# A change to a kernel

A Trainium2 kernel in raw Bass for eight cores. Each change is traced through the code before it is run; then its result is given, and at the end why.

## The inputs

From the reference program:

~~~python
kernel_name = 'mk_prb_d1_jaxref_r8_709e4a'
_drawn_inputs = setup_inputs
def setup_inputs(seed: int=0):
    np.random.seed(seed)
    _w = jnp.asarray
    def _L0_attn_setup():
        import jax, jax.numpy as jnp
        import numpy as np
        B, S, D = (4, 256, 256)
        H, HD = (16, 128)
        key = jax.random.key(seed)
        ks = jax.random.split(key, 5)
        sd = 1.0 / np.sqrt(D)
        return {'hidden_states': jax.random.normal(ks[0], (B, S, D), dtype=jnp.float32), 'Wq': jax.random.uniform(ks[1], (D, H * HD), jnp.float32, -sd, sd), 'Wk': jax.random.uniform(ks[2], (D, H * HD), jnp.float32, -sd, sd), 'Wv': jax.random.uniform(ks[3], (D, H * HD), jnp.float32, -sd, sd), 'Wo': jax.random.uniform(ks[4], (H * HD, D), jnp.float32, -sd, sd)}
    _L0_attn_in = _L0_attn_setup()
    def _L0_ffn_setup():
        import jax, jax.numpy as jnp
        import numpy as np
        HID = 256
        INTER = 1024
        NEXP = 8
        TOPK = 2
        EPS = 1e-05
        def _mock_fused_moe(x, selected_experts, routing_weights, expert_weight):
            y = jnp.einsum('bsh,hd->bsd', x, expert_weight)
            scale = routing_weights.sum(axis=-1, keepdims=True)
            return y * scale
        key = jax.random.key(seed)
        ks = jax.random.split(key, 6)
        s = lambda fan_in: 1.0 / np.sqrt(fan_in)
        return {'hidden_states': jax.random.normal(ks[0], (4, 512, HID), dtype=jnp.float32), 'gate_w': jax.random.uniform(ks[1], (HID, NEXP), jnp.float32, -s(HID), s(HID)), 'up_w': jax.random.uniform(ks[2], (HID, INTER), jnp.float32, -s(HID), s(HID)), 'down_w': jax.random.uniform(ks[3], (INTER, HID), jnp.float32, -s(INTER), s(INTER)), 'expert_weight': jax.random.normal(ks[4], (HID, HID), dtype=jnp.float32), 'ln_gamma': jnp.ones((HID,), jnp.float32), 'ln_beta': jnp.zeros((HID,), jnp.float32)}
    _L0_ffn_in = _L0_ffn_setup()
    _d = {'L0_attn_hidden_states': _L0_attn_in['hidden_states'], 'L0_attn_Wq': _L0_attn_in['Wq'], 'L0_attn_Wk': _L0_attn_in['Wk'], 'L0_attn_Wv': _L0_attn_in['Wv'], 'L0_attn_Wo': _L0_attn_in['Wo'], 'L0_ffn_gate_w': _L0_ffn_in['gate_w'], 'L0_ffn_up_w': _L0_ffn_in['up_w'], 'L0_ffn_down_w': _L0_ffn_in['down_w'], 'L0_ffn_expert_weight': _L0_ffn_in['expert_weight'], 'L0_ffn_ln_gamma': _L0_ffn_in['ln_gamma'], 'L0_ffn_ln_beta': _L0_ffn_in['ln_beta']}
    _x0 = _d['L0_attn_hidden_states']
    _d['L0_attn_hidden_states'] = jax.random.normal(jax.random.fold_in(jax.random.key(seed), 1), (4, 1024, 256), dtype=_x0.dtype)
    del _x0
    return _d
def setup_inputs(seed=0):
    import zlib
    import numpy as np
    out = dict(_drawn_inputs(seed))
    spreads = {'L0_ffn_ln_gamma': (1.0, 0.2), 'L0_ffn_ln_beta': (0.0, 0.1)}
    factors = {}
    for name, (base, spread) in spreads.items():
        noise = np.random.default_rng([zlib.crc32(name.encode()), seed]).standard_normal(out[name].shape)
        drawn = base * np.exp(spread * noise) if base else spread * noise
        out[name] = jnp.asarray(drawn.astype(out[name].dtype))
    for name, factor in factors.items():
        out[name] = (out[name] * factor).astype(out[name].dtype)
    return out
~~~

## The kernel

This version passes the check below. Parts that the changes do not touch are left out, as marked.

~~~python
from contextlib import ExitStack
import numpy as np
import concourse.bass as bass
import concourse.mybir as mybir
F32 = mybir.dt.float32
F32R = mybir.dt.float32r
I32 = mybir.dt.int32
ALU = mybir.AluOpType
ACT = mybir.ActivationFunctionType
CORES = 8
B, S, D = 4, 1024, 256
HEADS, P = 16, 128
INTER, EXPERTS = 1024, 8
BLOCK = 64
OWN = S // 2
KT = D // P
NT = S // P
QT = OWN // P
IT = INTER // P
GW = D + EXPERTS
PAIRS = HEADS // 2
SCALE = float(P) ** -0.5
EPS = 1e-5
MASKED = 1e30
RSQRT_GUESS = float(0x5F3759DF)
BANK = 512
SC = [0, 2]
OUT_BANK = 6
LAST_BANK = 0
SMALL_BANK = 2
TAIL = NT - 2
GROUP = 32
GROUPS = P // GROUP
WARM_UP = 26
HOLD = ((2, 4), (4, 4), (5, 3), (6, 1), (7, 1), (8, 1), (9, 1), (10, 1), (11, 1), (12, 1))
POOL_LO = tuple(range(TAIL))
SLOTS = QT * (QT + 1) // 2
FFN_BY = 2
PART_QK, PART_V, PART_O = (0, 1), 2, 3
EG, UP, DOWN = 4, 5, 6
PROLOGUE = [
    ("split", 0, 0, "pool"), ("norm", 0, 0, None), ("scale", 0, 0, "dve"), ("split", 4, 0, "pool"), ("scale", 0, 2, "dve"),
    ("scale", 0, 1, "act"), ("scale", 0, 3, "dve"), ("xturn", 0, 0, 4), ("xturn", 0, 1, 1), ("xturn", 0, 2, 3), ("xturn", 0, 3, 5),
    ("split", 5, 0, "pool"), ("norm", 0, 1, None), ("warm", 0, 0, 2), ("expert", 0, 0, 1), ("split", 2, 0, "pool"), ("qk", 0, 2, 5),
    ("qk", 0, 0, 3), ("warm", 0, 1, 0), ("warm", 0, 2, 1), ("scale", 0, 7, "act"), ("scale", 0, 4, "act"), ("split", 5, 1, "pool"),
    ("scale", 0, 5, "dve"), ("scale", 0, 6, "dve"), ("expert", 0, 1, 6), ("expert", 0, 2, 7), ("expert", 0, 3, 5), ("xturn", 0, 4, 4),
    ("xturn", 0, 5, 1), ("warm", 0, 3, 1), ("up", 0, 0, 7), ("split", 5, 2, "dve"), ("split", 5, 3, "dve"), ("qk", 0, 1, 4),
    ("hid", 0, 0, None), ("up", 0, 1, 1), ("up", 0, 2, 3), ("up", 0, 3, 6), ("scores", 0, 0, None), ("hid", 0, 1, None),
    ("hid", 0, 2, None), ("v", 0, 0, 7), ("hid", 0, 3, None), ("up", 1, 0, 3), ("up", 1, 1, 4), ("split", 6, 0, "pool"),
    ("split", 1, 0, "pool"), ("weights", 1, 0, None), ("exp", 0, 0, None), ("scores", 0, 1, None), ("beta", 0, 0, None), ("v", 0, 1, 5),
    ("v", 0, 2, 7), ("flip", 0, 0, None), ("flip", 0, 1, None), ("exp", 0, 1, None), ("exp", 0, 2, None), ("v", 0, 3, 4),
    ("scores", 0, 2, None), ("exp", 0, 3, None), ("hid", 1, 0, None), ("scores", 0, 3, None), ("flip", 0, 2, None), ("flip", 0, 3, None),
    ("hid", 1, 1, None), ("down", 0, 0, 6), ("down", 0, 1, 7), ("up", 1, 2, 4), ("up", 1, 3, 3), ("hid", 1, 2, None), ("hid", 1, 3, None),
    ("qk", 1, 0, 5), ("qk", 1, 1, 6), ("qk", 1, 2, 4), ("qk", 2, 0, 1), ("qk", 2, 1, 3), ("weights", 1, 1, None), ("scores", 1, 0, None),
    ("scores", 1, 1, None), ("exp", 1, 0, None), ("down", 1, 2, 7), ("exp", 1, 1, None), ("scores", 1, 2, None), ("qk", 2, 2, 6),
    ("part", 0, 0, None), ("part", 0, 1, None), ("flip", 1, 0, None), ("scores", 1, 3, None), ("flip", 1, 1, None), ("exp", 1, 2, None),
    ("flip", 1, 2, None), ("exp", 1, 3, None), ("flip", 1, 3, None), ("down", 1, 3, 5), ("scores", 2, 0, None), ("part", 0, 2, None),
    ("scores", 2, 1, None), ("weights", 2, 0, None), ("pv", 0, 0, None), ("flip", 2, 0, None), ("exp", 2, 0, None), ("part", 0, 3, None),
    ("part", 0, 4, None), ("part", 0, 5, None), ("exp", 2, 1, None), ("flip", 2, 1, None), ("pv", 0, 1, None), ("pv", 0, 2, None),
    ("qk", 3, 0, 4), ("qk", 3, 1, 3), ("qk", 3, 2, 7), ("weights", 1, 2, None), ("scores", 2, 2, None), ("scores", 2, 3, None),
    ("pv", 0, 3, None), ("exp", 2, 2, None), ("flip", 2, 2, None), ("flip", 2, 3, None), ("exp", 2, 3, None), ("fin", 0, 0, None),
]
PERIOD = [
    ("pv", -1, 5, None), ("pv", -1, 6, None), ("out", -1, 0, None), ("v", 1, 0, 1), ("part", 0, 0, None),
    ("scores", 2, 0, None), ("part", 0, 1, None), ("part", 0, 2, None), ("exp", 2, 0, None), ("scores", 2, 1, None),
    ("v", 1, 1, 3), ("flip", 2, 0, None), ("weights", 4, 0, None), ("weights", 2, 2, None), ("qk", 3, 0, 4), ("exp", 2, 1, None), ("wo", -1, 0, 7),
    ("pv", 0, 0, None), ("part", 0, 3, None), ("scores", 2, 2, None), ("qk", 3, 1, 5), ("pv", 0, 1, None), ("flip", 2, 1, None),
    ("part", 0, 4, None), ("part", 0, 5, None), ("exp", 2, 2, None), ("scores", 2, 3, None), ("fin", 0, 0, None),
    ("pv", 0, 2, None), ("flip", 2, 2, None), ("qk", 3, 2, 4), ("pv", 0, 3, None), ("exp", 2, 3, None), ("flip", 2, 3, None),
    ("pv", 0, 4, None), ("wo", -1, 1, 7), ("weights", 0, 3, None), ("add", 0, 0, None),
]
EPILOGUE = [
# ... lines 73 to 86 left out
def all_steps():
# ... lines 88 to 90 left out
    for period in range(-6, HEADS + 3):
        for kind, ahead, i, bank in PERIOD:
# ... lines 93 to 97 left out
            elif kind == "fin":
                if n < QT // 2:
                    steps.append((kind, n, i, bank))
            elif kind == "add":
                if FFN_BY <= n < FFN_BY + QT:
                    steps.append((kind, n, n - FFN_BY, bank))
# ... lines 104 to 110 left out
STEPS = all_steps()
def layer_kernel(nc, x, x_own, w, up_w, down_w, eg_w, causal, gamma, beta, out):
    with ExitStack() as ctx:
        def sb(name, shape, dt=F32):
            return ctx.enter_context(nc.sbuf_tensor(name, shape, dt))
        def sem(name):
            return ctx.enter_context(nc.semaphore(name))
        xT_hi, xT_lo = (sb(f"xT_{h}", [P, KT, S], F32R) for h in ("hi", "lo"))
        xq_eg = sb("xq_eg_or_moved0", [P, 2 * KT * (OWN + GW)], F32R)
        xq_hi, xq_lo = (xq_eg[:, a:a + KT * OWN].rearrange("p (k n) -> p k n", k=KT) for a in (0, KT * OWN))
        eg_hi, eg_lo = (xq_eg[:, a:a + KT * GW].rearrange("p (k n) -> p k n", k=KT) for a in (2 * KT * OWN, 2 * KT * OWN + KT * GW))
        qk_hi, qk_lo = (sb(f"qk_{h}", [P, 2, OWN + S], F32R) for h in ("hi", "lo"))
        v0, v1 = sb("v0", [P, 2, NT * 2 * P], F32R), sb("v1_or_hidden", [P, 2, NT * 2 * P], F32R)
        v_hi, v_lo = ([v[:, h, :].rearrange("p (t c) -> p t c", t=NT) for v in (v0, v1)] for h in (0, 1))
        hid_hi, hid_lo = v1[:, 0, :], v1[:, 1, :]
        up_pt = sb("up_or_pT", [P, 4096], F32R)
        up_hi, up_lo = (up_pt[:, a:a + KT * INTER].rearrange("p (k n) -> p k n", k=KT) for a in (0, KT * INTER))
        pT_hi, pT_lo = (up_pt[:, a:a + 3 * OWN].rearrange("p (r n) -> p r n", r=3) for a in (0, 3 * OWN))
        oT_hi, oT_lo = up_pt[:, 6 * OWN:7 * OWN], up_pt[:, 7 * OWN:8 * OWN]
        v_tail = sb("v_tail_or_eg_raw", [P, 2, 2 * 2 * P])
        SEEN = (2 + 4 + 6 + 8) * P
        prob = sb("prob_or_up_raw", [P, SEEN])
        blocks0, blocks1 = sb("blocks0_or_down_raw", [P, SEEN]), sb("blocks1_or_relu", [P, SEEN])
        w_raw = sb("w_raw_or_others", [P, 4, 512])
        w_hi, w_lo = (sb(f"w_{h}", [P, 4, 512], F32R) for h in ("hi", "lo"))
        down = sb("down_or_moved1", [P, 2 * IT * D], F32R)
        down_hi, down_lo = (down[:, a:a + IT * D].rearrange("p (i n) -> p i n", i=IT) for a in (0, IT * D))
        blocks = [blocks0, blocks1]
        moved = [xq_eg[:, 0:SEEN].bitcast(F32), down[:, 0:SEEN].bitcast(F32)]
        last_tail = blocks1[:, 0:2 * P]
        last_sum = blocks1[:, 2 * P:2 * P + D]
        relu = blocks1[:, 0:4 * 512].rearrange("p (a b) -> p a b", a=4)
        up_raw = prob[:, 0:KT * INTER].rearrange("p (k n) -> p k n", k=KT)
        down_raw, eg_raw = blocks0[:, 0:IT * D], v_tail[:, :, :].rearrange("p a b -> p (a b)")[:, 0:KT * GW]
        acc_y = sb("acc_y", [P, NT, D])
        acc, y = acc_y[:, 0:QT, :], acc_y[:, QT:NT, :]
        raw = [w_raw[:, a, :] for a in (0, 2, 1, 3)]
        others = w_raw[:, 2:4, :].rearrange("p a (b d) -> p (a b) d", b=2)
        gb = sb("gamma_beta", [P, 2, D])
        ident = sb("ident", [P, P])
        mask = sb("mask", [P, S])
        stats = sb("stats", [P, NT, 6])
        moments = sb("moments", [P, NT, 2])
        rstd, shifted, halved, tmp, tmp2 = (sb(n, [P, NT]) for n in ("rstd", "shifted_variance", "negated_half_of_it", "tmp", "tmp2"))
        guess, offset = sb("guess", [P, NT]), sb("negated_mean_by_rstd", [P, NT])
        top8, top2 = sb("top8", [P, QT, 8]), sb("top2", [P, QT])
        neg_max, prob_sum, prob_rcp = (sb(n, [P, 4 * QT]) for n in ("neg_max", "prob_sum", "prob_rcp"))
        ps = ctx.enter_context(nc.psum_tensor("ps", [P, 8 * BANK], F32))
        def bank(b, lo=0, n=BANK):
            return ps[:, b * BANK + lo:b * BANK + lo + n]
        s_own, s_others = [sem(f"x_own_loaded{i}") for i in range(2)], sem("x_others_loaded")
        s_eg, s_downraw = sem("eg_loaded"), sem("down_loaded")
        s_upraw = [sem(f"up_loaded{i}") for i in range(2)]
        s_mask, s_gb, s_out = sem("mask_loaded"), sem("gamma_beta_loaded"), sem("out_stored")
        s_first = [sem(f"first_weights_loaded{i}") for i in range(4)]
        s_raw = [sem(f"weights_loaded{i}") for i in range(4)]
        s_whi = [sem(f"weights_hi{i}") for i in range(4)]
        s_wlo = [sem(f"weights_split{i}") for i in range(4)]
        s_pool, s_dve = sem("pool_chain"), sem("vector_chain")
        s_const = sem("constants_made")
        s_moments, s_rstd, s_offset = sem("moments_made"), sem("rstd_made"), sem("offset_made")
        s_eghi, s_eglo, s_uphi, s_uplo, s_dnhi, s_dnlo = (sem(n) for n in ("eg_hi", "eg_split", "up_hi", "up_split", "down_hi", "down_split"))
        s_uplo_pool = sem("up_split_by_pool")
        s_xn, s_xn_act, s_xt, s_xthi, s_xtlo, s_xq = (sem(n) for n in ("xn_made", "xn_made_by_act", "x_turned", "xT_hi_made", "xT_lo_made", "own_moved"))
        s_ex, s_exread = sem("expert_done"), sem("expert_read")
        s_up, s_relu, s_sq, s_hhi, s_hlo = (sem(n) for n in ("up_done", "relu_made", "square_made", "hid_hi_made", "hid_lo_made"))
        s_dn, s_y, s_yn, s_fin, s_beta = (sem(n) for n in ("down_done", "y_made", "y_scaled", "ffn_added", "beta_added"))
        s_qk, s_qkhi, s_qklo = (sem(n) for n in ("qk_done", "qk_hi_made", "qk_lo_made"))
        s_v, s_vhi, s_vlo, s_vtail = (sem(n) for n in ("v_done", "v_hi_made", "v_lo_made", "v_tail_made"))
        s_sc, s_max, s_exp, s_rcp = (sem(n) for n in ("scores_done", "max_made", "exp_made", "rcp_made"))
        s_flip, s_pthi, s_ptlo, s_pv = (sem(n) for n in ("blocks_turned", "pT_hi_made", "pT_lo_made", "pv_done"))
        s_moved = [sem("blocks_moved0"), sem("blocks_moved1")]
        s_turned, s_tail = sem("last_head_turned"), sem("last_head_tail_copied")
        s_ptlo_pool = sem("pT_lo_made_by_pool")
        s_othi, s_otlo = sem("oT_hi_made"), sem("oT_lo_made")
        s_wo, s_acc = sem("wo_done"), sem("acc_added")
        s_scaled, s_acc_pool = sem("last_sum_scaled"), sem("acc_added_by_pool")
        def sc_cols(i):
            return ps[:, SC[i % 2] * BANK:SC[i % 2] * BANK + 2 * P * (i + 1)]
        def prob_at(i):
            lo = P * i * (i + 1)
            return prob[:, lo:lo + 2 * P * (i + 1)]
        def slot_of(g, t):
            return (0, 3, 5, 6)[g] + t
        def blocks_of(n, gs, t):
            tiles = blocks[n % 2][:, :].rearrange("p (b t j) -> p t b j", t=SLOTS, j=GROUP)
            return tiles[:, slice(slot_of(gs[0], t), slot_of(gs[-1], t) + 1, max(1, slot_of(gs[-1], t) - slot_of(gs[0], t))), :, :]
        def moved_of(n, kt):
            g = kt // 2
            first = slot_of(g, g)
            tile = moved[n % 2].rearrange("p (r a t j) -> p r a t j", r=2, t=SLOTS, j=GROUP)[:, kt % 2, :, first:first + QT - g, :]
            return tile.rearrange("p a t j -> p t a j")
        def move(n, m):
            a, b = divmod(m, GROUPS)
            source = blocks[n % 2][GROUP * a:GROUP * (a + 1), :].rearrange("p (r b w) -> p r b w", r=2, b=GROUPS)
            target = moved[n % 2][GROUP * b:GROUP * (b + 1), :].rearrange("p (r a w) -> p r a w", r=2, a=GROUPS)
            return target[:, :, a, :], source[:, :, b, :]
        def qk_out(h, u, parts):
            if h == 0 and u < 2:
                return parts[:, 0, OWN:OWN + S].rearrange("p (u o j) -> p u o j", o=2, j=BLOCK)[:, :, u, :]
            at = (u + 1) % 3 * OWN
            return parts[:, h % 2, at:at + OWN]
        def qk_in(h, u, b):
            return bank(b).rearrange("p (u j) -> p u j", j=BLOCK) if h == 0 and u < 2 else bank(b)
        def up_half(t, h):
            return t.rearrange("p (k n) -> p k n", k=KT)[:, :, h * 4 * P:(h + 1) * 4 * P]
        def up_cols(t, i):
            return t[:, :, i * 2 * P:(i + 1) * 2 * P]
        def x_out(i, parts):
            if i < QT:
                return parts[0][:, :, i * P:(i + 1) * P].rearrange("p k (u j) -> p k u j", j=BLOCK)
            cols = slice((i - QT) * 4 * P, (i - QT + 1) * 4 * P)
            return parts[1][:, :, cols].rearrange("p k (u o j) -> p k u o j", o=2, j=BLOCK)[:, :, :, 1, :]
        def turned(i, b):
            tiles = 1 if i < QT else 2
            return bank(b, 0, tiles * KT * P).rearrange("p (k u j) -> p k u j", k=KT, j=BLOCK)
        def v_out(p, u, parts):
            return parts[p % 2][:, 2 * u:2 * u + 2, :].rearrange("p t c -> p (t c)")
        def parts(kt, lo):
            return [t[:, kt % 3, lo:OWN] for t in (pT_hi, pT_lo)]
        def by_slot(part):
            return part.rearrange("p (t a j) -> p t a j", a=GROUPS, j=GROUP)
        def lo_by_pool(n, kt):
            return kt in POOL_LO and n < HEADS - 2
        def lo_count(n, kt):
            return sum(lo_by_pool(h, k) == lo_by_pool(n, kt) for h in range(n + 1) for k in range(TAIL) if (h, k) <= (n, kt))
        def x_tile(t):
            return acc[:, t, :] if t < QT else others[:, t - QT, :]
        def xn_tile(t):
            return y[:, t, :] if t < QT else others[:, t - QT, :]
        def made_by(kind, n, i):
            where = next(step[3] for step in STEPS if step[:3] == (kind, n, i))
            before = STEPS[:[step[:3] for step in STEPS].index((kind, n, i)) + 1]
            return where, sum(step[0] == kind and step[1] == n and step[3] == where for step in before)
        def wait_moved(engine, n):
            engine.wait_ge(s_moved[n % 2], 16 * GROUPS * GROUPS * (n // 2 + 1))
        def qk_count(n, i):
            return 3 * n + ((2, 3, 1)[i] if n == 0 else i + 1)
        def out_piece(n, i):
            if n < HEADS - 1:
                return OUT_BANK, slice(0, OWN), TAIL
            return ((OUT_BANK, slice(0, OWN // 2), TAIL // 2), (LAST_BANK, slice(OWN // 2, OWN), TAIL))[i]
        def wo_tiles(n, i):
            return (i,) if n == HEADS - 1 else (2 * i, 2 * i + 1)
        def out_parts(n, cols):
            return [slice(a, a + P) for a in (2 * P, 3 * P)] if cols.start else [cols]
        def pv_count(n, kt):
            return (TAIL + 1) * n + kt + 1
        def deviations(engine, link, ts):
            r, t, u = rstd[:, ts], tmp[:, ts], tmp2[:, ts]
            def times_sum(dst, a, c, b):
                link(engine.tensor_scalar(u, a, c, None, ALU.add))
                return engine.tensor_tensor(dst, u, b, ALU.mult)
            engine.tensor_scalar(halved[:, ts], moments[:, ts, 1], EPS, -0.5, ALU.add, ALU.mult)
            link(engine.tensor_scalar(shifted[:, ts], moments[:, ts, 1], EPS, None, ALU.add))
            link(engine.tensor_scalar(r.bitcast(I32), shifted[:, ts].bitcast(I32), -0.5, RSQRT_GUESS, ALU.mult, ALU.add))
            link(engine.tensor_tensor(t, r, halved[:, ts], ALU.mult))
            link(engine.tensor_tensor(t, t, r, ALU.mult))
            engine.tensor_scalar(halved[:, ts], halved[:, ts], 1.5 ** 3, None, ALU.mult)
            link(times_sum(shifted[:, ts], t, 5.0 / 3.0, t))
            link(times_sum(r, shifted[:, ts], 1.25, r))
            link(engine.tensor_tensor(t, r, halved[:, ts], ALU.mult))
            link(engine.tensor_tensor(t, t, r, ALU.mult))
            return times_sum(r, t, 1.5 ** 2, r)
        def deviations_by_dve(dve, link, half):
            ts = slice(half * QT, half * QT + QT)
            h, t, s, u, again, made, var = (bank(SMALL_BANK, (7 * half + n) * NT, QT) for n in range(7))
            g, s2, r = guess[:, ts], tmp[:, ts], tmp2[:, ts]
            dve.tensor_scalar(h, moments[:, ts, 1], EPS, -0.5, ALU.add, ALU.mult)
            link(dve.tensor_scalar(var, moments[:, ts, 1], EPS, None, ALU.add))
            link(dve.tensor_scalar(g.bitcast(I32), var.bitcast(I32), -0.5, RSQRT_GUESS, ALU.mult, ALU.add))
            link(dve.tensor_tensor(t, h, g, ALU.mult))
            dve.tensor_tensor(s, t, g, ALU.mult)
            link(dve.tensor_tensor(s2, t, g, ALU.mult))
            link(dve.scalar_tensor_tensor(out=u, in0=s, scalar=5.0 / 3.0, in1=s2, op0=ALU.add, op1=ALU.mult))
            link(dve.scalar_tensor_tensor(out=r, in0=u, scalar=1.25, in1=g, op0=ALU.add, op1=ALU.mult))
            link(dve.scalar_tensor_tensor(out=again, in0=h, scalar=1.5 ** 3, in1=r, op0=ALU.mult, op1=ALU.mult))
            link(dve.tensor_tensor(u, again, r, ALU.mult))
            dve.scalar_tensor_tensor(out=made, in0=u, scalar=1.5 ** 2, in1=r, op0=ALU.add, op1=ALU.mult)
            dve.scalar_tensor_tensor(out=rstd[:, ts], in0=u, scalar=1.5 ** 2, in1=r, op0=ALU.add, op1=ALU.mult).then_inc(s_rstd, 1)
            dve.wait_ge(s_rstd, half + 1)
            dve.scalar_tensor_tensor(out=offset[:, ts], in0=made, scalar=-1.0, in1=moments[:, ts, 0], op0=ALU.mult, op1=ALU.mult).then_inc(s_offset, 1)
        block = ctx.enter_context(nc.Block())
        @block.sync
        def _(sp):
            for a in range(2):
                sp.dma_start(acc[:, 2 * a:2 * a + 2, :], x_own[:, 2 * a:2 * a + 2, :]).then_inc(s_own[a], 16)
            sp.dma_start(raw[0], w[0, 0]).then_inc(s_first[0], 16)
            sp.dma_start(eg_raw, eg_w).then_inc(s_eg, 16)
            for a in range(2):
                rest = x[BLOCK:P].rearrange("p (t a) d -> p a t d", a=2)[:, a]
                sp.dma_start(others[a * BLOCK:(a + 1) * BLOCK], rest).then_inc(s_others, 16)
            sp.dma_start(up_half(prob[:, 0:KT * INTER], 0), up_half(up_w, 0)).then_inc(s_upraw[0], 16)
            sp.dma_start(raw[PART_V], w[0, PART_V]).then_inc(s_first[PART_V], 16)
            sp.dma_start(up_half(prob[:, 0:KT * INTER], 1), up_half(up_w, 1)).then_inc(s_upraw[1], 16)
            sp.dma_start(mask[:, S - 2 * P:S], causal).then_inc(s_mask, 16)
            sp.wait_ge(s_upraw[1], 16)
            sp.wait_ge(s_xtlo, QT)
            for dst, src in ((xT_hi, xq_hi), (xT_lo, xq_lo)):
                for k in range(KT):
                    own = dst[:, k, :].rearrange("p (u o j) -> p u o j", o=2, j=BLOCK)[:, :, 0, :]
                    sp.dma_start(own.bitcast(F32), src[:, k, :].rearrange("p (u j) -> p u j", j=BLOCK).bitcast(F32)).then_inc(s_xq, 16)
            sp.wait_ge(s_xt, QT + 2)
            sp.dma_start(down_raw, down_w).then_inc(s_downraw, 16)
            sp.dma_start(raw[1], w[0, 1]).then_inc(s_first[1], 16)
            sp.dma_start(raw[PART_O], w[0, PART_O]).then_inc(s_first[PART_O], 16)
            sp.dma_start(gb[:, 0, :], gamma.rearrange("(a d) -> a d", a=1).broadcast_to([P, D])).then_inc(s_gb, 16)
            sp.dma_start(gb[:, 1, :], beta.rearrange("(a d) -> a d", a=1).broadcast_to([P, D])).then_inc(s_gb, 16)
            for n in range(HEADS - 1):
                sp.wait_ge(s_flip, 4 * n + 4)
                if n == 0:
                    sp.wait_ge(s_ex, QT)
                    sp.wait_ge(s_up, 8)
                    sp.wait_ge(s_qk, 3)
                    sp.wait_ge(s_xq, 16 * 2 * KT)
                elif n == 1:
                    sp.wait_ge(s_dn, QT)
                else:
                    sp.wait_ge(s_pv, pv_count(n - 2, TAIL))
                for m in range(GROUPS * GROUPS):
                    sp.dma_start(*move(n, m)).then_inc(s_moved[n % 2], 16)
            for i in range(1, QT):
                sp.wait_ge(s_acc, 2 * (HEADS - 1) + i)
                if i == 1:
                    sp.wait_ge(s_acc_pool, 1)
                tiles = slice(0, 2) if i == 1 else slice(i, i + 1)
                sp.dma_start(out[:, tiles, :], acc[:, tiles, :]).then_inc(s_out, 16)
            sp.wait_ge(s_out, (QT - 1) * 16)
        @block.gpsimd
        def _(pool):
            links = [0]
            def link(ins, _=None):
                links[0] += 1
                ins.then_inc(s_pool, 1)
                pool.wait_ge(s_pool, links[0])
            def split_low(p, part):
                pool.wait_ge(s_whi[part], p + 1)
                low(w_lo[:, part, :], raw[part], w_hi[:, part, :]).then_inc(s_wlo[part], 1)
                next_raw(p, part)
            def next_raw(p, part):
                if p + 1 < PAIRS:
                    pool.wait_ge(s_wlo[part], p + 1)
                    pool.dma_start(raw[part], w[p + 1, part]).then_inc(s_raw[part], 16)
            def low(dst, raw, high):
                return pool.tensor_tensor(dst, raw, high.bitcast(F32), ALU.subtract)
            link(pool.memset(ident[:, :], 0.0))
            pool.affine_select(out=ident[:, :], in_=ident[:, :], compare_op=ALU.not_equal, fill=1.0, base=0,
                               pattern=[[-1, P]], channel_multiplier=1).then_inc(s_const, 1)
            link(pool.memset(mask[:, 0:S - 2 * P], 0.0))
            eg_flat = [t[:, :, :].rearrange("p k n -> p (k n)") for t in (eg_hi, eg_lo)]
            down_flat = [t[:, :, :].rearrange("p i n -> p (i n)") for t in (down_hi, down_lo)]
            for kind, n, i, where in STEPS:
                if kind == "split":
                    if n in (*PART_QK, PART_V, PART_O):
                        if where == "pool":
# ... lines 366 to 370 left out
                    elif n == EG:
                        pool.wait_ge(s_xn, sum(step[0] == "scale" and step[2] < QT and step[3] == "dve" for step in STEPS))
                        pool.wait_ge(s_eghi, 1)
                        low(eg_flat[1], eg_raw, eg_flat[0]).then_inc(s_eglo, 1)
# ... lines 375 to 380 left out
                elif kind == "hid":
                    j, cols = 4 * n + i, slice(i * 512, (i + 1) * 512)
                    pool.wait_ge(s_hhi, j + 1)
                    low(hid_lo[:, cols], relu[:, 2 + j % 2, :], hid_hi[:, cols]).then_inc(s_hlo, 1)
# ... lines 385 to 391 left out
                elif kind == "fin" and n == QT // 2 - 1:
                    pool.wait_ge(s_moments, 3)
                    deviations(pool, link, slice(0, QT)).then_inc(s_rstd, 1)
                elif kind == "wo" and (n, i) == (HEADS - 1, 0):
                    pool.wait_ge(s_acc, 2 * n - 1)
                    pool.wait_ge(s_scaled, 1)
                    pool.tensor_tensor(acc[:, 0, :], acc[:, 0, :], last_sum, ALU.add).then_inc(s_acc_pool, 1)
                elif kind == "beta":
                    pool.wait_ge(s_gb, 32)
                    pool.wait_ge(s_xt, QT)
                    for t in range(QT):
                        pool.tensor_tensor(acc[:, t, :], acc[:, t, :], gb[:, 1, :], ALU.add).then_inc(s_beta, 1)
        @block.tensor
        def _(pe):
            free = {}
            def take(*banks):
                for b in banks:
                    if b in free:
                        pe.wait_ge(*free[b])
            def three(dst, w_parts, m_parts, first, final):
                for i, (a, c) in enumerate(((0, 1), (1, 0), (0, 0))):
                    mm = pe.matmul(dst, w_parts[a], m_parts[c], start=first and i == 0, stop=final and i == 2)
                return mm
            def half_x(k, o):
                return [t[:, k, :].rearrange("p (u o j) -> p u o j", o=2, j=BLOCK)[:, :, o, :] for t in (xT_hi, xT_lo)]
            pe.wait_ge(s_const, 1)
            for _ in range(WARM_UP):
                pe.transpose(bank(0, 0, P), ident[:, :], ident[:, :])
            for links, turnings in HOLD:
                pe.wait_ge(s_dve, links)
                for _ in range(turnings):
                    pe.transpose(bank(0, 0, P), ident[:, :], ident[:, :])
            for kind, n, i, where in STEPS:
# ... lines 425 to 427 left out
                elif kind == "xturn":
                    take(where)
                    tiles = (i,) if i < QT else (2 * i - QT, 2 * i - QT + 1)
                    for a, t in enumerate(tiles):
                        by, count = made_by("scale", 0, t)
                        pe.wait_ge(s_xn if by == "dve" else s_xn_act, count)
                        for k in range(KT):
# ... lines 435 to 453 left out
                elif kind == "v":
# ... lines 455 to 459 left out
                    for a in range(2):
                        t = 2 * i + a
                        for k in range(KT):
                            cols = slice(k * 2 * P, (k + 1) * 2 * P)
                            mm = three(bank(where, a * 2 * P, 2 * P), (xT_hi[:, k, t * P:(t + 1) * P], xT_lo[:, k, t * P:(t + 1) * P]),
                                       (w_hi[:, PART_V, cols], w_lo[:, PART_V, cols]), k == 0, k == KT - 1)
# ... lines 466 to 476 left out
                elif kind == "up":
                    take(where)
                    by, count = made_by("split", UP, i)
                    pe.wait_ge(s_uplo if by == "dve" else s_uplo_pool, count)
                    pe.wait_ge(s_xtlo, 2 * n + 2)
                    for a in range(2):
                        cols = slice((2 * i + a) * P, (2 * i + a + 1) * P)
                        for k in range(KT):
                            mm = three(bank(where, a * 2 * P, 2 * P), (up_hi[:, k, cols], up_lo[:, k, cols]),
# ... lines 486 to 499 left out
                elif kind == "scores":
                    pe.wait_ge(s_qklo, 3 * n + 3)
                    here = (SC[i % 2], SC[i % 2] + 1) if i >= 2 else (SC[i % 2],)
                    take(*here)
                    q = slice(i * P, (i + 1) * P)
                    width = 2 * P * (i + 1)
                    for lo in range(0, width, BANK):
                        hi = min(width, lo + BANK)
                        ks = slice(OWN + lo, OWN + hi)
                        mm = three(sc_cols(i)[:, lo:hi], (qk_hi[:, n % 2, q], qk_lo[:, n % 2, q]), (qk_hi[:, n % 2, ks], qk_lo[:, n % 2, ks]), True, True)
                    mm.then_inc(s_sc, 1)
# ... lines 511 to 524 left out
                elif kind == "pv":
                    h = slice((n % 2) * P, (n % 2 + 1) * P)
                    last = n == HEADS - 1
                    if i == 0:
# ... lines 529 to 554 left out
                elif kind == "wo":
# ... lines 556 to 561 left out
                    for a, t in enumerate(wo_tiles(n, i)):
                        cols = slice((n % 2) * D, (n % 2 + 1) * D)
                        mm = three(bank(where, a * D, D), (oT_hi[:, t * P:(t + 1) * P], oT_lo[:, t * P:(t + 1) * P]),
                                   (w_hi[:, PART_O, cols], w_lo[:, PART_O, cols]), True, True)
# ... lines 566 to 568 left out
        def _(act):
            def hi(dst, src, scale=1.0):
                return act.activation(dst, src, ACT.Copy, scale=scale)
            for kind, n, i, where in STEPS:
                if kind == "split":
                    if n == EG:
                        act.wait_ge(s_eg, 16)
                        hi(eg_hi[:, :, :].rearrange("p k n -> p (k n)"), eg_raw).then_inc(s_eghi, 1)
                    elif n == UP:
                        act.wait_ge(s_upraw[i // 2], 16)
                        hi(up_cols(up_hi, i), up_cols(up_raw, i)).then_inc(s_uphi, 1)
                    elif n == DOWN:
                        act.wait_ge(s_downraw, 16)
                        hi(down_hi[:, :, :], down_raw.rearrange("p (i n) -> p i n", i=IT)).then_inc(s_dnhi, 1)
                    else:
                        act.wait_ge(s_first[n], 16)
                        hi(w_hi[:, n, :], raw[n]).then_inc(s_whi[n], 1)
                elif kind == "weights":
                    if n == 0:
                        act.wait_ge(s_first[i], 16)
                    else:
                        act.wait_ge(s_raw[i], 16 * n)
                        if i in PART_QK:
                            act.wait_ge(s_qk, 3 * (2 * (n - 1) + i) + 3)
                        elif i == PART_V:
                            act.wait_ge(s_v, 4 * n)
                        else:
                            act.wait_ge(s_wo, 4 * n)
                    hi(w_hi[:, i, :], raw[i]).then_inc(s_whi[i], 1)
                elif kind == "xturn":
                    act.wait_ge(s_xt, i + 1)
                    hi(x_out(i, (xq_hi, xT_hi)), turned(i, where)).then_inc(s_xthi, 1)
                elif kind == "scale" and where == "act":
                    act.wait_ge(s_offset, i // QT + 1)
                    act.activation(xn_tile(i), x_tile(i), ACT.Identity, bias=offset[:, i:i + 1], scale=rstd[:, i:i + 1]).then_inc(s_xn_act, 1)
                elif kind == "qk":
                    act.wait_ge(s_qk, qk_count(n, i))
                    hi(qk_out(n, i, qk_hi), qk_in(n, i, where), -SCALE if i == 2 else 1.0).then_inc(s_qkhi, 1)
                elif kind == "v":
                    act.wait_ge(s_v, 4 * n + i + 1)
                    if n == 1:
                        act.wait_ge(s_dn, QT)
                    if i < 3:
                        hi(v_out(n, i, v_hi), bank(where)).then_inc(s_vhi, 1)
                    else:
                        if n == 0:
                            act.wait_ge(s_eglo, 1)
                        hi(v_tail[:, n % 2, :], bank(where)).then_inc(s_vtail, 1)
                elif kind == "up":
                    j = 4 * n + i
                    act.wait_ge(s_up, j + 1)
                    if j >= 2:
                        act.wait_ge(s_sq, j - 1)
                    act.activation(relu[:, j % 2, :], bank(where), ACT.Relu).then_inc(s_relu, 1)
                elif kind == "hid":
                    j = 4 * n + i
                    act.wait_ge(s_sq, j + 1)
                    if n == 1:
                        act.wait_ge(s_dn, 2)
                    hi(hid_hi[:, i * 512:(i + 1) * 512], relu[:, 2 + j % 2, :]).then_inc(s_hhi, 1)
                elif kind == "exp":
                    act.wait_ge(s_max, 4 * n + i + 1)
                    if n == 0 and i == 0:
                        for by, made in (("dve", s_uplo), ("pool", s_uplo_pool)):
                            done = [step for step in STEPS if step[:2] == ("split", UP) and step[3] == by]
                            if done:
                                act.wait_ge(made, len(done))
                    if n > 0:
                        act.wait_ge(s_flip, 4 * (n - 1) + i + 1)
                    at = 4 * (n % 4) + i
                    act.activation(prob_at(i), sc_cols(i), ACT.Exp, bias=neg_max[:, at:at + 1], scale=-1.0,
                                   accum_out=prob_sum[:, at:at + 1]).then_inc(s_exp, 1)
                elif kind == "part":
# ... lines 642 to 644 left out
                        wait_moved(act, n)
                    if n == 0 and i == 0:
                        act.wait_ge(s_up, 8)
                    if i == TAIL:
                        wait_moved(act, n - 2)
                        hi(last_tail, bank(where, 0, 2 * P)).then_inc(s_tail, 1)
                        continue
                    if TAIL * n + i >= 3:
                        act.wait_ge(s_pv, pv_count(*divmod(TAIL * n + i - 3, TAIL)))
                    lo = P * (i // 2)
                    if n == HEADS - 1:
                        hi(parts(i, lo)[0], bank(where, lo, OWN - lo)).then_inc(s_pthi, 1)
                    else:
                        hi(by_slot(parts(i, lo)[0]), moved_of(n, i)).then_inc(s_pthi, 1)
                elif kind == "out":
                    b, cols, done = out_piece(n, i)
                    act.wait_ge(s_pv, pv_count(n, done))
                    hi(oT_hi[:, cols], bank(b)[:, cols]).then_inc(s_othi, 1)
                elif kind == "wo" and (n, i) == (HEADS - 1, 0):
                    act.wait_ge(s_rcp, n + 1)
                    act.wait_ge(s_wo, 2 * n + 1)
                    at = 4 * (n % 4)
                    hi(last_sum, bank(where, 0, D), prob_rcp[:, at:at + 1]).then_inc(s_scaled, 1)
        @block.vector
        def _(dve):
            links = [0]
            def link(ins):
                links[0] += 1
                ins.then_inc(s_dve, 1)
                dve.wait_ge(s_dve, links[0])
            def statistics(src, t):
                links[0] += 1
                dve.bn_stats(stats[:, t, :], src).then_inc(s_dve, 1)
            def take_moments(first, last):
                dve.wait_ge(s_dve, links[0])
                for t in range(first, last):
                    ins = dve.bn_aggr(moments[:, t, :], stats[:, t, :])
                ins.then_inc(s_moments, 1)
            for kind, n, i, where in STEPS:
                if kind == "norm":
                    for t in range(i * QT, i * QT + QT):
                        if t < QT:
                            dve.wait_ge(s_own[t // 2], 16)
                        elif t == QT:
                            dve.wait_ge(s_others, 2 * 16)
                        statistics(x_tile(t), t)
                    take_moments(i * QT, i * QT + QT)
                    dve.wait_ge(s_moments, i + 1)
                    deviations_by_dve(dve, link, i)
                elif kind == "scale" and where == "dve":
                    dve.tensor_scalar(xn_tile(i), x_tile(i), moments[:, i, 0:1], rstd[:, i:i + 1], ALU.subtract, ALU.mult).then_inc(s_xn, 1)
                elif kind == "split" and where == "dve":
                    if n == UP:
                        dve.wait_ge(s_uphi, i + 1)
                        dve.tensor_tensor(up_cols(up_lo, i), up_cols(up_raw, i), up_cols(up_hi, i).bitcast(F32), ALU.subtract).then_inc(s_uplo, 1)
                    elif n == EG:
                        dve.wait_ge(s_eghi, 1)
                        dve.tensor_tensor(eg_lo[:, :, :].rearrange("p k n -> p (k n)"), eg_raw, eg_hi[:, :, :].rearrange("p k n -> p (k n)").bitcast(F32),
                                          ALU.subtract).then_inc(s_eglo, 1)
                    else:
                        dve.wait_ge(s_whi[n], 1)
                        dve.tensor_tensor(w_lo[:, n, :], raw[n], w_hi[:, n, :].bitcast(F32), ALU.subtract).then_inc(s_wlo[n], 1)
                elif kind == "xturn":
                    dve.wait_ge(s_xthi, i + 1)
                    dve.tensor_tensor(x_out(i, (xq_lo, xT_lo)), turned(i, where),
                                      x_out(i, (xq_hi, xT_hi)).bitcast(F32), ALU.subtract).then_inc(s_xtlo, 1)
                elif kind == "qk":
                    dve.wait_ge(s_qkhi, qk_count(n, i))
                    h = qk_out(n, i, qk_hi).bitcast(F32)
                    if i == 2:
                        ins = dve.scalar_tensor_tensor(out=qk_out(n, i, qk_lo), in0=bank(where), scalar=-SCALE, in1=h, op0=ALU.mult, op1=ALU.subtract)
                    else:
                        ins = dve.tensor_tensor(qk_out(n, i, qk_lo), qk_in(n, i, where), h, ALU.subtract)
                    ins.then_inc(s_qklo, 1)
                elif kind == "v":
# ... lines 720 to 726 left out
                elif kind == "up":
                    j = 4 * n + i
                    dve.wait_ge(s_relu, j + 1)
                    if j >= 2:
                        dve.wait_ge(s_hlo, j - 1)
                    dve.scalar_tensor_tensor(out=relu[:, 2 + j % 2, :], in0=bank(where), scalar=0.0, in1=relu[:, j % 2, :], op0=ALU.max, op1=ALU.mult).then_inc(s_sq, 1)
                elif kind == "down":
                    if i == 0:
                        dve.wait_ge(s_exread, QT)
                        link(dve.tensor_tensor(top2[:, :], top8[:, :, 0], top8[:, :, 1], ALU.add))
                    dve.wait_ge(s_dn, i + 1)
                    dve.scalar_tensor_tensor(out=y[:, i, :], in0=y[:, i, :], scalar=top2[:, i:i + 1], in1=bank(where, 0, D),
                                             op0=ALU.mult, op1=ALU.add).then_inc(s_y, 1)
                elif kind == "fin":
                    dve.wait_ge(s_y, QT)
                    for t in (2 * n, 2 * n + 1):
                        statistics(y[:, t, :], t)
                    if n == QT // 2 - 1:
                        take_moments(0, QT)
                elif kind == "add":
                    dve.wait_ge(s_rstd, 3)
                    dve.scalar_tensor_tensor(out=y[:, i, :], in0=y[:, i, :], scalar=moments[:, i, 0:1], in1=gb[:, 0, :],
                                             op0=ALU.subtract, op1=ALU.mult).then_inc(s_yn, 1)
                    dve.wait_ge(s_yn, i + 1)
                    dve.wait_ge(s_acc, 2 * n)
                    dve.scalar_tensor_tensor(out=acc[:, i, :], in0=y[:, i, :], scalar=rstd[:, i:i + 1], in1=acc[:, i, :],
                                             op0=ALU.mult, op1=ALU.add).then_inc(s_fin, 1)
                elif kind == "scores":
                    dve.wait_ge(s_sc, 4 * n + i + 1)
# ... lines 756 to 758 left out
                    at = 4 * (n % 4) + i
                    dve.tensor_tensor_reduce(out=sc_cols(i), in0=sc_cols(i), in1=mask[:, S - 2 * P * (i + 1):S], scale=1.0, scalar=MASKED,
                                             op0=ALU.add, op1=ALU.min, accum_out=neg_max[:, at:at + 1]).then_inc(s_max, 1)
                elif kind == "flip":
                    dve.wait_ge(s_exp, 4 * n + i + 1)
# ... lines 764 to 781 left out
                elif kind == "out":
                    four = slice(4 * (n % 4), 4 * (n % 4) + 4)
                    b, cols, _ = out_piece(n, i)
                    for part in out_parts(n, cols):
# ... lines 786 to 789 left out
                elif kind == "wo" and (n, i) != (HEADS - 1, 0):
# ... lines 791 to 798 left out
                    for a, t in enumerate(wo_tiles(n, i)):
                        at = 4 * (n % 4) + t
                        ins = dve.scalar_tensor_tensor(out=acc[:, t, :], in0=bank(where, a * D, D), scalar=prob_rcp[:, at:at + 1],
                                                       in1=acc[:, t, :], op0=ALU.mult, op1=ALU.add)
                    ins.then_inc(s_acc, 1)
def causal_mask(parity):
    mask = np.zeros((2, BLOCK, 2, 2, BLOCK), np.float32)
    mask[0, :, 1] = MASKED
    for a in range(2):
        mask[a, :, a, 0, :][np.triu_indices(BLOCK, 1)] = MASKED
        if parity == 0:
            mask[a, :, a, 1, :] = MASKED
    return mask.reshape(P, 2 * P)
def build_program(nc, shapes):
    args = [nc.dram_tensor(name, shape, F32, kind="ExternalInput").ap() for name, shape in shapes]
    out = nc.dram_tensor("out", (P, QT, D), F32, kind="ExternalOutput").ap()
    layer_kernel(nc, *args, out)
def kernel(L0_attn_hidden_states, L0_attn_Wq, L0_attn_Wk, L0_attn_Wv, L0_attn_Wo, L0_ffn_gate_w, L0_ffn_up_w, L0_ffn_down_w,
           L0_ffn_expert_weight, L0_ffn_ln_gamma, L0_ffn_ln_beta):
    import concourse.bacc as bacc
    from concourse.bass_utils import run_bass_kernel_spmd
    def rows(a):
        return np.asarray(a).reshape(-1, P, a.shape[1]).transpose(1, 0, 2)
    def by_head(a):
        return rows(a).reshape(P, KT, HEADS, P).transpose(2, 0, 1, 3)
# ... lines 824 to 831 left out
    }
    x = np.asarray(L0_attn_hidden_states).reshape(B, NT, 2, BLOCK, D)
    in_maps = []
    for core in range(CORES):
        batch, parity = divmod(core, 2)
        mine = x[batch, :, ::-1] if parity else x[batch]
        in_maps.append({
            "x": np.ascontiguousarray(mine.reshape(NT, P, D).transpose(1, 0, 2)),
            "x_own": np.ascontiguousarray(mine[:, 0].reshape(QT, P, D).transpose(1, 0, 2)),
            **shared, "causal": causal_mask(parity), "gamma": np.asarray(L0_ffn_ln_gamma), "beta": np.asarray(L0_ffn_ln_beta),
# ... lines 842 to 844 left out
    results = run_bass_kernel_spmd(nc, in_maps, core_ids=list(range(CORES))).results
    full = np.empty((B, NT, 2, BLOCK, D), np.float32)
    for core in range(CORES):
        batch, parity = divmod(core, 2)
        full[batch, :, parity] = results[core]["out"].transpose(1, 0, 2).reshape(NT, BLOCK, D)
    return full.reshape(B, S, D)
~~~

## The check

Each version is built for the chip and then run in the instruction-level simulator with its race detector on. The run must end, and the outputs must be finite and agree with the reference within bounds. A version can fail by a data race, a semaphore race, a deadlock, NaN or inf, wrong values, a read of memory that it has not written, or a refusal by the build. The simulator fills memory that was never written with NaN and refuses most reads of bytes that still belong to an earlier tile.

## Change 1, to the kernel above

~~~diff
--- before.py
+++ after.py
@@ -1,4 +1,5 @@
 from contextlib import ExitStack
+import math
 import numpy as np
 import concourse.bass as bass
 import concourse.mybir as mybir
@@ -31,15 +32,16 @@
 TAIL = NT - 2
 GROUP = 32
 GROUPS = P // GROUP
+LN_SCALE = 2.0 ** -46
 WARM_UP = 26
-HOLD = ((2, 4), (4, 4), (5, 3), (6, 1), (7, 1), (8, 1), (9, 1), (10, 1), (11, 1), (12, 1))
+HOLD = ((2, 4), (4, 4), (5, 4), (6, 2), (7, 1))
 POOL_LO = tuple(range(TAIL))
 SLOTS = QT * (QT + 1) // 2
 FFN_BY = 2
 PART_QK, PART_V, PART_O = (0, 1), 2, 3
 EG, UP, DOWN = 4, 5, 6
 PROLOGUE = [
-    ("split", 0, 0, "pool"), ("norm", 0, 0, None), ("scale", 0, 0, "dve"), ("split", 4, 0, "pool"), ("scale", 0, 2, "dve"),
+    ("norm", 0, 0, None), ("split", 0, 0, "pool"), ("scale", 0, 0, "dve"), ("split", 4, 0, "pool"), ("scale", 0, 2, "dve"),
     ("scale", 0, 1, "act"), ("scale", 0, 3, "dve"), ("xturn", 0, 0, 4), ("xturn", 0, 1, 1), ("xturn", 0, 2, 3), ("xturn", 0, 3, 5),
     ("split", 5, 0, "pool"), ("norm", 0, 1, None), ("warm", 0, 0, 2), ("expert", 0, 0, 1), ("split", 2, 0, "pool"), ("qk", 0, 2, 5),
     ("qk", 0, 0, 3), ("warm", 0, 1, 0), ("warm", 0, 2, 1), ("scale", 0, 7, "act"), ("scale", 0, 4, "act"), ("split", 5, 1, "pool"),
@@ -152,6 +154,7 @@
         stats = sb("stats", [P, NT, 6])
         moments = sb("moments", [P, NT, 2])
         rstd, shifted, halved, tmp, tmp2 = (sb(n, [P, NT]) for n in ("rstd", "shifted_variance", "negated_half_of_it", "tmp", "tmp2"))
+        root_bias = sb("biases_of_log_and_exp", [P, 2])
         guess, offset = sb("guess", [P, NT]), sb("negated_mean_by_rstd", [P, NT])
         top8, top2 = sb("top8", [P, QT, 8]), sb("top2", [P, QT])
         neg_max, prob_sum, prob_rcp = (sb(n, [P, 4 * QT]) for n in ("neg_max", "prob_sum", "prob_rcp"))
@@ -168,6 +171,7 @@
         s_wlo = [sem(f"weights_split{i}") for i in range(4)]
         s_pool, s_dve = sem("pool_chain"), sem("vector_chain")
         s_const = sem("constants_made")
+        s_bias, s_root = sem("root_biases_made"), sem("first_root_by_act")
         s_moments, s_rstd, s_offset = sem("moments_made"), sem("rstd_made"), sem("offset_made")
         s_eghi, s_eglo, s_uphi, s_uplo, s_dnhi, s_dnlo = (sem(n) for n in ("eg_hi", "eg_split", "up_hi", "up_split", "down_hi", "down_split"))
         s_uplo_pool = sem("up_split_by_pool")
@@ -272,6 +276,20 @@
             link(engine.tensor_tensor(t, r, halved[:, ts], ALU.mult))
             link(engine.tensor_tensor(t, t, r, ALU.mult))
             return times_sum(r, t, 1.5 ** 2, r)
+        def own_log():
+            return tmp[:, 0:QT], guess[:, 0:QT]
+        def own_deviations(dve, link):
+            ts = slice(0, QT)
+            h, t, s, made = (bank(SMALL_BANK, n * NT, QT) for n in range(4))
+            g = own_log()[1]
+            link(dve.tensor_scalar(h, moments[:, ts, 1], EPS, -0.5, ALU.add, ALU.mult))
+            dve.wait_ge(s_root, 2)
+            link(dve.tensor_tensor(t, h, g, ALU.mult))
+            link(dve.tensor_tensor(s, t, g, ALU.mult))
+            dve.scalar_tensor_tensor(out=made, in0=s, scalar=1.5, in1=g, op0=ALU.add, op1=ALU.mult)
+            dve.scalar_tensor_tensor(out=rstd[:, ts], in0=s, scalar=1.5, in1=g, op0=ALU.add, op1=ALU.mult).then_inc(s_rstd, 1)
+            dve.wait_ge(s_rstd, 1)
+            dve.scalar_tensor_tensor(out=offset[:, ts], in0=made, scalar=-1.0, in1=moments[:, ts, 0], op0=ALU.mult, op1=ALU.mult).then_inc(s_offset, 1)
         def deviations_by_dve(dve, link, half):
             ts = slice(half * QT, half * QT + QT)
             h, t, s, u, again, made, var = (bank(SMALL_BANK, (7 * half + n) * NT, QT) for n in range(7))
@@ -598,6 +616,13 @@
                 elif kind == "xturn":
                     act.wait_ge(s_xt, i + 1)
                     hi(x_out(i, (xq_hi, xT_hi)), turned(i, where)).then_inc(s_xthi, 1)
+                elif (kind, i) == ("norm", 0):
+                    log, root = own_log()
+                    act.wait_ge(s_bias, 2)
+                    act.wait_ge(s_moments, 1)
+                    act.activation(log, moments[:, 0:QT, 1], ACT.Ln, bias=root_bias[:, 0:1], scale=LN_SCALE).then_inc(s_root, 1)
+                    act.wait_ge(s_root, 1)
+                    act.activation(root, log, ACT.Exp, bias=root_bias[:, 1:2], scale=-0.5).then_inc(s_root, 1)
                 elif kind == "scale" and where == "act":
                     act.wait_ge(s_offset, i // QT + 1)
                     act.activation(xn_tile(i), x_tile(i), ACT.Identity, bias=offset[:, i:i + 1], scale=rstd[:, i:i + 1]).then_inc(s_xn_act, 1)
@@ -668,6 +693,8 @@
         @block.vector
         def _(dve):
             links = [0]
+            dve.memset(root_bias[:, 0:1], EPS * LN_SCALE).then_inc(s_bias, 1)
+            dve.memset(root_bias[:, 1:2], 0.5 * math.log(LN_SCALE)).then_inc(s_bias, 1)
             def link(ins):
                 links[0] += 1
                 ins.then_inc(s_dve, 1)
@@ -690,7 +717,10 @@
                         statistics(x_tile(t), t)
                     take_moments(i * QT, i * QT + QT)
                     dve.wait_ge(s_moments, i + 1)
-                    deviations_by_dve(dve, link, i)
+                    if i == 0:
+                        own_deviations(dve, link)
+                    else:
+                        deviations_by_dve(dve, link, i)
                 elif kind == "scale" and where == "dve":
                     dve.tensor_scalar(xn_tile(i), x_tile(i), moments[:, i, 0:1], rstd[:, i:i + 1], ALU.subtract, ALU.mult).then_inc(s_xn, 1)
                 elif kind == "split" and where == "dve":
~~~

### Trace

1. Hunks in order:
- `import math`: host only.
- `LN_SCALE = 2.0 ** -46`. `HOLD` now ends `(5, 4), (6, 2), (7, 1)`: PE's waits on `s_dve`.
- `PROLOGUE`: `("norm", 0, 0, None)` moves ahead of `("split", 0, 0, "pool")`.
- New SBUF tensor `root_bias` [128, 2].
- New semaphores `s_bias`, `s_root`.
- New `own_log` (`tmp[:, 0:4]`, `guess[:, 0:4]`) and `own_deviations` (PSUM bank 2, `rstd`, `offset`, `s_rstd`, `s_offset`).
- ACT gets a branch for norm 0: Ln, then Exp.
- DVE gets two memsets at its start.
- DVE's norm 0 calls `own_deviations`; norm 1 keeps `deviations_by_dve`.

2. `HOLD` against the links. Does `s_dve` still reach every value PE waits for? For t = 0..3, `statistics` adds one each: 1, 2, 3, 4. `take_moments` waits for 4 and increments only `s_moments`. `own_deviations` links h (5), t (6), s (7). The two later writes of (s + 1.5)·g are not linked. The largest value in `HOLD` is 7, met without norm 1 or any PE work. The former count was 4 + 8 = 12, which matches the former last entry `(12, 1)`. The memsets increment `s_bias`, so they do not shift the count. Later DVE links count from `links[0]` itself and stay consistent. In the printed lines only `HOLD` waits on absolute `s_dve` values.

3. Can the new ACT and DVE waits form a cycle? ACT's first printed step is now norm 0: `act.wait_ge(s_bias, 2)`, met by two memsets that wait for nothing; `act.wait_ge(s_moments, 1)`, met by the last `bn_aggr` of norm 0. DVE issues that before `dve.wait_ge(s_root, 2)`, needing only `s_own[0]` and `s_own[1]`, both from SP's first two DMAs. ACT then raises `s_root` to 1, waits for 1, and raises it to 2. DVE proceeds. ACT's split of part 0 follows, with its wait on `s_first[0]`, a DMA that SP issues without a wait. Pool's split waits for `s_whi[0]`, supplied after that. PE at 7 depends on DVE and ACT, and through DVE on SP's first two DMAs. There is no cycle.

4. Does the moved tuple disturb other loops? Pool has no norm branch and DVE's split branch needs `where == "dve"`, so Pool and DVE keep their order. `made_by` counts one kind with one n, so swapping two kinds changes no count. ACT's test `(kind, i) == ("norm", 0)` excludes norm 1. `all_steps` is partly left out; the printed prologue gives the relevant order.

5. `root_bias`: who writes it before ACT reads? Column 0 is EPS·2^-46, about 1.4e-19; column 1 is 0.5·ln(2^-46), about -15.94. Both are ordinary fp32 values. Each memset carries its own increment, so `s_bias` >= 2 requires both. No write follows. Closed by `act.wait_ge(s_bias, 2)`.

6. `moments` as ACT's input: four `bn_aggr` instructions, the last incrementing. Is the increment enough for tiles 0..2? The Trainium skill's PSUM page says the VectorE queue is strict FIFO, and its VectorE page says that the next op does not start until the pipe empties, though that is not a visibility fence for a following read on DVE. Here the reader waits for the completion of the fourth instruction, behind three earlier ones. Pool's `deviations` reads the same four columns across engines behind `s_moments` >= 3, also signalled by the last of a group. The order holds.

7. Same-engine reads after writes. The skill warns that DVE's DRAIN does not protect a read of the preceding result. Ln writes `log`; `act.wait_ge(s_root, 1)` stands before Exp reads it. On DVE, h is linked before t reads it, t before s, and s before `made` and the `rstd` write. `made` has no increment of its own, but the `rstd` write behind it does, and `dve.wait_ge(s_rstd, 1)` precedes the `offset` read; one instruction lies between `made` and that read. DVE's scales read `rstd` after the same wait. Closed.

8. Reuse of `tmp` and `guess`. ACT writes columns 0..3. Norm 1 uses `ts = slice(4, 8)`, disjoint bytes. Pool's `deviations(pool, link, slice(0, QT))` later writes `tmp[:, 0:4]`; is Exp's read of it ordered first? Pool waits for `s_moments` >= 3, which DVE raises after passing `s_root` >= 2, after Exp has completed. `guess` columns 0..3 get no later printed write. Exp completes before DVE reads them, by `s_root` 2. The retired use of `tmp2` columns 0..3 leaves no reader unserved: Pool's `times_sum` writes `u` before reading it.

9. Semaphore increments: could a wait be met by the wrong one? `s_root` has one incrementer, and its second increment comes after the first was awaited. `s_rstd` goes 1 (norm 0), 2 (norm 1), 3 (Pool); `s_offset` goes 1, 2. Both are as before, and ACT's `i // QT + 1` still fits.

10. PSUM bank 2. `own_deviations` uses columns 0..27 in groups of four at 0, 8, 16, 24; norm 1 starts at 56. The printed warm-up and `HOLD` transposes use bank 0. Scores of odd i use bank 2 only after `s_qklo`, raised by DVE after both norms. The `warm` lines are left out, but their steps come after the first four `xturn` steps, hence after `own_deviations`: `xturn` waits for scales made from `rstd`.
Does any DVE instruction take two PSUM inputs, the second of which would read as zeros? t: h PSUM, g SBUF. s: t PSUM, g SBUF. `made` and `rstd`: s PSUM, g SBUF. `offset`: `made` PSUM, `moments` SBUF. Each has one, and every PSUM write is fp32.

11. Values. Ln gives ln(v + eps) - 31.88. Exp gets -0.5 of that plus -15.94, so +15.94 cancels and the result is (v + eps)^-0.5. The sign is right. One ulp near 32 costs about 1e-6 relative in the root. Then s = -0.5(v + eps)g² and (s + 1.5)·g is one Newton step; an error e becomes about 1.5e². Even e = 5e-4 leaves 4e-7. Ln's input, near 1.4e-14, is positive and finite, so no NaN arises. `offset` = -rstd·mean, as ACT's Identity scale needs.

12. Legality. ACT takes a per-partition bias pointer and an immediate scale on an SBUF input; the skill's ScalarE page lists both Ln and Exp. The `moments` read has a step of two elements within the partition.
Space: xT 16,384; xq_eg 12,416; qk 24,576; v 32,768; up_pt 16,384; v_tail 4,096; prob and blocks 30,720; w 24,576; down 16,384; acc_y 8,192; gb, ident and mask 6,656; small ones 816. The sum is 193,968 bytes, plus 8, against about 212,992. It fits.

13. Weighing: no fault was found. The riskiest new access is DVE's read of `guess[:, 0:4]` written by ACT, closed by `dve.wait_ge(s_root, 2)`; next is the shortened `HOLD`, closed by the count reaching exactly 7. The forecast is that the version passes; the residue is the lines left out and the activation tables' accuracy.

Verdict before the run: it passes the check (chance of passing: 90 in 100).

### Result

The version passed the check.

## Why change 1 passed

A near version failed with a data race:

~~~text
PsumBankConflict: PSUM bank conflict (core 0): Activation WRITE(ps) and the earlier DVE WRITE(ps) both use PSUM bank 2, partitions 0-31, and nothing orders them: the earlier instruction is DVE instruction #11 and engine Activation is only synchronized with DVE instructions through #10.
[cut]
~~~

From that version to this one:

~~~diff
--- before.py
+++ after.py
@@ -278,5 +278,5 @@
             return times_sum(r, t, 1.5 ** 2, r)
         def own_log():
-            return bank(SMALL_BANK, 4 * NT, QT), guess[:, 0:QT]
+            return tmp[:, 0:QT], guess[:, 0:QT]
         def own_deviations(dve, link):
             ts = slice(0, QT)
~~~

The place most easily broken is the overlap of ACT's Ln with DVE's first write in `own_deviations`. ACT starts Ln after `act.wait_ge(s_moments, 1)`. DVE passes `dve.wait_ge(s_moments, i + 1)` at the same count and writes `h`, at the start of `SMALL_BANK` (bank 2). Its `dve.wait_ge(s_root, 2)` stands only after that write, so nothing orders `h` against Ln.

What keeps this right is `return tmp[:, 0:QT], guess[:, 0:QT]`: Ln and Exp write SBUF, and ACT does not touch bank 2 here.

The near version returned `bank(SMALL_BANK, 4 * NT, QT)` for the log. Its columns 32 to 35 overlap none of DVE's 0 to 27, yet the bank is the same. The message names Activation WRITE(ps), DVE WRITE(ps) and bank 2. ACT synchronized through DVE #10 fits two memsets, four `bn_stats` and four `bn_aggr`, so #11 is likely `h` and the ACT write likely Ln; the message does not name the lines. The deciding rule is in the message and on the Trainium skill's PSUM page: two engines may not access one bank and quadrant at once, even at different addresses.

The other new reads are held by `s_bias`, `s_moments` and `s_root`, and inside `own_deviations` also by the `s_dve` links and `s_rstd`. The value argument for Ln, Exp and one Newton step was borne out by the simulator.

The trace in hindsight. The outcome follows from steps 3, 6, 7, 8 and 10. Step 8 records that ACT writes `tmp` columns 0..3, and step 10 checks bank 2, but only for DVE, PE and the later scores. No step asks whether ACT's Ln runs beside DVE's unordered write of `h`, which is the risk the near version shows. Step 13 named the read of `guess[:, 0:4]` instead, which `dve.wait_ge(s_root, 2)` does close. Recounts agree: 4 + 3 = 7 links, 4 + 8 = 12 before, 193,968 bytes before `root_bias`. Steps 4 and 10 met left-out lines and rested on printed order and waits. The result settles the doubts on left-out lines and table accuracy for the simulator only; the chip is not run.

To carry over. When part of a VectorE chain with PSUM scratch moves to ScalarE, check which bank each engine touches between the shared wait and the join, since disjoint columns of one bank do not keep them apart.
